# Rework of the final reduction: samples interleaved over partitions, the last two chunks finished bank by bank, and the output summed on the Vector engine

A Trainium2 kernel in raw Bass, reviewed for correctness before it was run.

## The reference

~~~python
import numpy as np
import jax
import jax.numpy as jnp
def _softmax(x, axis=-1):
    return jax.nn.softmax(x, axis=axis)
def _gelu(x):
    return jax.nn.gelu(x, approximate=True)
def _silu(x):
    return jax.nn.silu(x)
def _sigmoid(x):
    return jax.nn.sigmoid(x)
def _layernorm(x, axis=-1, eps=1e-05):
    m = jnp.mean(x, axis=axis, keepdims=True)
    v = jnp.var(x, axis=axis, keepdims=True)
    return (x - m) / jnp.sqrt(v + eps)
def _scatter_add(tgt, idx, src, axis=0):
    return tgt.at[idx].add(src)
def _segment_sum(src, seg, n):
    return jax.ops.segment_sum(src, seg, n)
kernel_name = 'mk_rec_standalone_d1_rec_r8_704400'
def setup_inputs(seed: int=0):
    np.random.seed(seed)
    _w = jnp.asarray
    def _rec_inputs():
        import jax
        import jax.numpy as jnp
        _rk = jax.random.key(seed)
        r_inputs = -0.00103678 + 1.00048 * jax.random.normal(jax.random.fold_in(_rk, 1), (512, 40, 16), jnp.float32)
        return r_inputs
    r_inputs = _rec_inputs()
    def _L0_rec_setup():
        import jax, jax.numpy as jnp
        import numpy as np
        B, M, D = (256, 40, 16)
        UNITS = [100, 100, 100]
        W_SCALE = 0.05
        key = jax.random.key(seed)
        ks = jax.random.split(key, 6)
        inputs = jax.random.normal(ks[0], (B, M, D), dtype=jnp.float32)
        W0 = jax.random.normal(ks[1], (M, M, UNITS[0]), dtype=jnp.float32) * W_SCALE
        W1 = jax.random.normal(ks[2], (M, UNITS[0], UNITS[1]), dtype=jnp.float32) * W_SCALE
        W2 = jax.random.normal(ks[3], (M, UNITS[1], UNITS[2]), dtype=jnp.float32) * W_SCALE
        b0 = jnp.zeros((UNITS[0],), dtype=jnp.float32)
        b1 = jnp.zeros((UNITS[1],), dtype=jnp.float32)
        b2 = jnp.zeros((UNITS[2],), dtype=jnp.float32)
        lin_w = jax.random.normal(ks[4], (sum(UNITS), 1), dtype=jnp.float32) * W_SCALE
        lin_b = jnp.zeros((1,), dtype=jnp.float32)
        return {'inputs': inputs, 'W0': W0, 'W1': W1, 'W2': W2, 'b0': b0, 'b1': b1, 'b2': b2, 'lin_w': lin_w, 'lin_b': lin_b}
    _L0_rec_all = _L0_rec_setup()
    _L0_rec_in = {k: v for k, v in _L0_rec_all.items() if k in ('W0', 'W1', 'W2', 'b0', 'b1', 'b2', 'lin_w', 'lin_b')}
    del _L0_rec_all
    return {'r_inputs': r_inputs, 'L0_rec_W0': _L0_rec_in['W0'], 'L0_rec_W1': _L0_rec_in['W1'], 'L0_rec_W2': _L0_rec_in['W2'], 'L0_rec_b0': _L0_rec_in['b0'], 'L0_rec_b1': _L0_rec_in['b1'], 'L0_rec_b2': _L0_rec_in['b2'], 'L0_rec_lin_w': _L0_rec_in['lin_w'], 'L0_rec_lin_b': _L0_rec_in['lin_b']}
def reference(r_inputs, L0_rec_W0, L0_rec_W1, L0_rec_W2, L0_rec_b0, L0_rec_b1, L0_rec_b2, L0_rec_lin_w, L0_rec_lin_b):
    import jax
    import jax.numpy as jnp
    def _L0_rec_ref(inputs, W0, W1, W2, b0, b1, b2, lin_w, lin_b):
        import jax, jax.numpy as jnp
        import numpy as np
        B, M, D = (256, 40, 16)
        UNITS = [100, 100, 100]
        W_SCALE = 0.05
        Ws = [W0, W1, W2]
        bs = [b0, b1, b2]
        base = inputs
        curr = base
        logit = []
        for Wk, bk in zip(Ws, bs):
            z = jnp.einsum('bid,bjd->bdij', base, curr)
            curr = jnp.einsum('bdij,ijh->bhd', z, Wk) + bk[None, :, None]
            logit.append(curr)
        pooled = jnp.sum(jnp.concatenate(logit, axis=1), axis=-1)
        out = pooled @ lin_w + lin_b
        return out
    y = _L0_rec_ref(r_inputs, L0_rec_W0, L0_rec_W1, L0_rec_W2, L0_rec_b0, L0_rec_b1, L0_rec_b2, L0_rec_lin_w, L0_rec_lin_b)
    return y
_drawn_inputs = setup_inputs
def setup_inputs(seed=0):
    import zlib
    import numpy as np
    out = dict(_drawn_inputs(seed))
    spreads = {'L0_rec_b0': (0.0, 0.1), 'L0_rec_b1': (0.0, 0.292), 'L0_rec_b2': (0.0, 0.294)}
    factors = {}
    for name, (base, spread) in spreads.items():
        noise = np.random.default_rng([zlib.crc32(name.encode()), seed]).standard_normal(out[name].shape)
        drawn = base * np.exp(spread * noise) if base else spread * noise
        out[name] = jnp.asarray(drawn.astype(out[name].dtype))
    for name, factor in factors.items():
        out[name] = (out[name] * factor).astype(out[name].dtype)
    return out
~~~

## The kernel before

This version passed the check below.

~~~python
from contextlib import ExitStack
import concourse.bass as bass
from concourse import mybir
B, M, D = 512, 40, 16
H = 100
F = M + 1
J = H + 1
T = 3
C = (F // 2 + 1) // T
P = F + 1
K = T * P
U = D // 2
N = 2 * B
NCH = U * C
SLOTS = 2 * C
BODY = 2 * C
PRODUCT_AT = C + 3
C1_AT = C + 2
SELECTED = 6
VP = 4
VG = 5
VK = 4
VROWS = VG * H // VK
VW = 8 * J
QT = 32
CONST_ROW = M // 4
GI = 5
LOWER = F // 2 + 1
UPPER = F - LOWER
NG = 5
GW = 1024
LAST = (F - 2 * GI * (NG - 1)) * J
W1_CUTS = (0, 1, 2, 3, 4, NG)
W1_ORDER = (4, 0, 1, 2, 3)
D_ORDER = (4, 0, 1, 2, 3)
UPPER_AT = (31, 36, 26, 21)
DR = 64
LEFT = 2 * (C - 1)
RIGHT = P + T - 1 + C - 1 - F
DW = LEFT + F + RIGHT
DB = 48
DS = 10
WC_CUTS = (0, 1, 3, 5, C)
WQ_CUTS = (0, 2, C)
PREP_CUTS = (0, 2, 4, C)
GATHER_AT = 7
GATHER = [(side, t, piece) for piece in range(len(WQ_CUTS) - 1) for side in range(2) for t in range(T)]
GATHER_SP = [g for g in GATHER if g[0] == 0] + [(1, 0, 0)]
LOW_AT = 64
SW = 128 + C - 1
WARM = 8
OR = 4
ON = B // OR
E_AT = 0
Z_AT = E_AT + DR
ZW = QT + VG
ROW_AT = Z_AT + VK * ZW
HOT_AT = ROW_AT + J
B2_AT = HOT_AT + QT
LB_AT = B2_AT + 1
LW_AT = LB_AT + 1
SMALL = LW_AT + OR
PT = 128
TILES = N // PT
BTS = B // PT
TP = 256
STATS = BTS * U
TPB = B // TP
def build(nc, xa, xw, w0_pairs, w1x, w2h, pick, small, ident, out):
    fp32, f32r = mybir.dt.float32, mybir.dt.float32r
    ALU, ACT = mybir.AluOpType, mybir.ActivationFunctionType
    with ExitStack() as ctx:
        def sb(name, shape, dt=fp32):
            return ctx.enter_context(nc.sbuf_tensor(name, shape, dt))
        def sem(name):
            return ctx.enter_context(nc.semaphore(name))
        z_high = sb("z_high", [128, SLOTS, N], f32r)
        z_low = sb("z_low", [128, SLOTS, N], f32r)
        xb_z = sb("xb_z", [128, C, N])
        x_a = sb("x_a", [128, 2, N])
        weights = sb("weights", [128, C, 4 * J], f32r)
        ident_sb = sb("ident_sb", [PT, PT])
        stats = sb("stats", [PT, STATS])
        pair_sb = sb("pair_sb", [128, 2 * C * J])
        w2_d = sb("w2_d", [128, VP * VW])
        w1_post = sb("w1_post", [128, (NG - 1) * GW + LAST])
        small_sb = sb("small_sb", [128, SMALL])
        pick_sb = sb("pick_sb", [128, SW])
        select_r = sb("select_r", [K, SW], f32r)
        v_rows = sb("v_rows", [128, J])
        v_sb = sb("v_sb", [J, DR])
        const_sb = sb("const_sb", [OR, 1])
        ones = sb("ones", [J, 2 * OR - 1])
        warm_sb = sb("warm_sb", [128, B], mybir.dt.bfloat16)
        acc = sb("acc", [J, N])
        out_sb = sb("out_sb", [OR, ON])
        spread = small_sb[:, E_AT:E_AT + DR]
        lw3 = small_sb[0:H, LW_AT:LW_AT + OR]
        lw2_row = small_sb[0:H, ROW_AT:ROW_AT + J]
        lw2_hot = small_sb[0:H, HOT_AT:HOT_AT + QT]
        b2 = small_sb[0:H, B2_AT:B2_AT + 1]
        linb = small_sb[0:OR, LB_AT:LB_AT + 1]
        w0_sides = pair_sb.ap().rearrange("p (c s j) -> p c s j", s=2, j=J)
        q_sides = pair_sb.ap().rearrange("p (s n) -> p s n", s=2)
        x_split = z_high[:, SLOTS - 1, :]
        c1_sb = w1_post[0:J, 0:N]
        c_sb = [w1_post[:, i * N:i * N + TILES * J].rearrange("p (t j) -> p t j", j=J) for i in range(2)]
        prod = w1_post[:, 2 * N:2 * N + TILES * J].rearrange("p (t j) -> p t j", j=J)
        prod_pairs = w1_post[:, 2 * N:2 * N + TILES * J].rearrange("p (d t j) -> p t d j", t=BTS, j=J)
        ps = [ctx.enter_context(nc.psum_tensor(f"ps{i}", [128, 2 * N], fp32)) for i in range(2)]
        c1_ps = [ps[i][:, 0:N] for i in range(2)]
        q_ps = [ps[i][:, N:2 * N] for i in range(2)]
        tiles_ps = [ps[i].ap().rearrange("p (t n) -> p t n", n=TP) for i in range(2)]
        sel_ps = (c1_ps[0],) + (c1_ps[1], q_ps[0]) * (SELECTED // 2 + 1)
        warm_ps = q_ps[1][:, 0:B]
        v_ps = q_ps[1][:, 0:J]
        vt_ps = q_ps[1][0:J, B:B + DR]
        const_ps = q_ps[1][0:OR, N - 1:N]
        d_ps = [q_ps[1][:, i * B:i * B + GI * J] for i in range(2)]
        out_ps = c1_ps[0][0:OR, 0:ON]
        d_dram = nc.dram_tensor("d_dram", [DR, DW * J], fp32, kind="Internal")
        xb_loaded = [sem(f"xb_loaded{c}") for c in range(C)]
        xa_first = sem("xa_first")
        xa_loaded = [sem(f"xa_loaded{i}") for i in range(2)]
        w0_loaded = [sem(f"w0_loaded{i}") for i in range(len(WC_CUTS) - 1)]
        w1_loaded = [sem(f"w1_loaded{i}") for i in range(len(W1_CUTS) - 1)]
        w1_last_upper = sem("w1_last_upper")
        w2_loaded = [sem(f"w2_loaded{i}") for i in range(VP)]
        small_loaded, pick_loaded = sem("small_loaded"), sem("pick_loaded")
        selected, selected_first = sem("selected"), sem("selected_first")
        formed_first = sem("formed_first")
        d_stored = sem("d_stored")
        dpair_loaded = [sem(f"dpair_loaded{i}") for i in range(len(WQ_CUTS) - 1)]
        out_stored = sem("out_stored")
        v_multiplied, v_rows_copied = sem("v_multiplied"), sem("v_rows_copied")
        v_turned, v_copied = sem("v_turned"), sem("v_copied")
        const_done = sem("const_done")
        const_copied, select_rounded = sem("const_copied"), sem("select_rounded")
        dgroup_done, dgroup_copied = sem("dgroup_done"), sem("dgroup_copied")
        dgroup_copied_dve = sem("dgroup_copied_dve")
        wc_sums, wc_highs, wc_ready = sem("wc_sums"), sem("wc_highs"), sem("wc_ready")
        wq_sums, wq_highs, wq_ready = sem("wq_sums"), sem("wq_highs"), sem("wq_ready")
        last_sums, last_highs, last_ready = sem("last_sums"), sem("last_highs"), sem("last_ready")
        cleared, filled, equals_cleared = sem("cleared"), sem("filled"), sem("equals_cleared")
        z_done, high_done, low_done = sem("z_done"), sem("high_done"), sem("low_done")
        c1_done, c1_copied = sem("c1_done"), sem("c1_copied")
        z_slots_free, q_psum_free = sem("z_slots_free"), sem("q_psum_free")
        xa_high, xa_split = sem("xa_high"), sem("xa_split")
        summed, summed_parts, ident_loaded = sem("summed"), sem("summed_parts"), sem("ident_loaded")
        half_done, half_copied = sem("half_done"), sem("half_copied")
        half_multiplied, half_summed = sem("half_multiplied"), sem("half_summed")
        total_done, out_ready = sem("total_done"), sem("out_ready")
        block = ctx.enter_context(nc.Block())
        def gather_d(eng, side, t, piece):
            c0 = max(WQ_CUTS[piece], 1 if side == 1 and t == 0 else 0)
            c1 = WQ_CUTS[piece + 1]
            a, b = LEFT - (C - 1) * t, LEFT + t + c0
            row, column, c_step = (a, b, 1) if side == 0 else (b, a, DW)
            src = bass.AP(tensor=d_dram, offset=(row * DW + column) * J,
                          ap=[[(DW + 1) * J, P], [c_step * J, c1 - c0], [1, J]])
            eng.dma_start(q_sides[P * t:P * (t + 1), side, c0 * J:c1 * J].rearrange("p (c j) -> p c j", j=J), src
                         ).then_inc(dpair_loaded[piece], 16)
        def store_d(eng, upper, column, first, n, rows):
            r0, r1 = rows
            eng.dma_start(d_dram[r0:r1, column * J:(column + n) * J],
                         w2_d[DR * upper + r0:DR * upper + r1, first * J:(first + n) * J]).then_inc(d_stored, 16)
        def weight(s, c0, c1):
            return weights[0:K, c0:c1, s * J:(s + 1) * J]
        def half_tiles(h):
            return slice(h * BTS, (h + 1) * BTS)
        @block.sync
        def _(sp):
            def load_xa(u, par):
                sp.dma_start(x_a[:, par, :], xa[:, bass.ds(u * N, N)]).then_inc(xa_loaded[par], 16)
            def load_first_xa(h, loaded):
                cols = slice(h * B, (h + 1) * B)
                sp.dma_start(x_a[:, 0, cols], xa[:, cols]).then_inc(loaded, 16)
            def load_xb(u, c):
                sp.dma_start(xb_z[:, c, :], xw[c:c + 128, bass.ds(u * N, N)]).then_inc(xb_loaded[c], 16)
            def load_w0(i):
                cols = slice(WC_CUTS[i] * 2 * J, WC_CUTS[i + 1] * 2 * J)
                sp.dma_start(pair_sb[:, cols], w0_pairs[:, cols]).then_inc(w0_loaded[i], 16)
            def load_w2(i):
                cols = slice(i * VW, (i + 1) * VW)
                sp.dma_start(w2_d[:, cols], w2h[:, cols]).then_inc(w2_loaded[i], 16)
            def load_w1(i):
                cols = slice(W1_CUTS[i] * GW, min(W1_CUTS[i + 1] * GW, (NG - 1) * GW + LAST))
                sp.dma_start(w1_post[:, cols], w1x[:, cols]).then_inc(w1_loaded[i], 16)
            def load_w1_half(first, n, loaded):
                cols = slice(W1_ORDER[-1] * GW + first, W1_ORDER[-1] * GW + first + n)
                sp.dma_start(w1_post[:, cols], w1x[:, cols]).then_inc(loaded, 16)
            load_first_xa(0, xa_first)
            load_first_xa(1, xa_loaded[0])
            load_w0(0)
            sp.dma_start(small_sb[:, :], small).then_inc(small_loaded, 16)
            for i in range(VP):
                load_w2(i)
            load_w0(1)
            for i in W1_ORDER[:-1]:
                load_w1(i)
            load_w1_half(0, GI * J, w1_loaded[W1_ORDER[-1]])
            load_w1_half(GI * J, GI * J, w1_last_upper)
            load_w0(2)
            load_w0(3)
            for c in range(SELECTED + 1, C):
                load_xb(0, c)
            sp.wait_ge(dgroup_copied, 1)
            store_d(sp, 0, LEFT + 4 * GI, 4 * GI, LOWER - 4 * GI, (8, 8 + DB))
            sp.wait_ge(dgroup_copied, 3)
            store_d(sp, 0, LEFT, 0, 2 * GI, (0, DB))
            store_d(sp, 1, LEFT + UPPER_AT[0], 0, 2 * GI, (DR - DB, DR))
            store_d(sp, 0, LEFT + F, 0, RIGHT, (32, DR))
            store_d(sp, 1, LEFT - 2 * GI, 0, 2 * GI, (0, 32))
            sp.wait_ge(dgroup_copied_dve, 1)
            store_d(sp, 0, LEFT + 2 * GI, 2 * GI, GI, (0, DB))
            store_d(sp, 1, LEFT + UPPER_AT[2], 2 * GI, GI, (DR - DB, DR))
            store_d(sp, 1, 0, 3 * GI - (LEFT - 2 * GI), LEFT - 2 * GI, (0, 32))
            sp.wait_ge(equals_cleared, 1)
            sp.wait_ge(d_stored, 16 * DS)
            for side, t, piece in GATHER:
                if (side, t, piece) in GATHER_SP:
                    gather_d(sp, side, t, piece)
            for piece in range(len(WQ_CUTS) - 1):
                sp.wait_ge(dpair_loaded[piece], 16 * sum(g[2] == piece for g in GATHER))
            load_xa(1, 1)
            for c in range(C):
                sp.wait_ge(low_done, c + 1)
                load_xb(1, c)
            sp.dma_start(ident_sb[:, :], ident).then_inc(ident_loaded, 16)
            with sp.Fori(0, U // 2 - 1) as it:
                for par in range(2):
                    u = it * 2 + (2 + par)
                    sp.wait_ge(z_done, (it * 2 + (1 + par)) * C)
                    load_xa(u, par)
                    for c in range(C):
                        sp.wait_ge(low_done, (it * 2 + (1 + par)) * C + (c + 1))
                        load_xb(u, c)
            sp.wait_ge(out_ready, 1)
            sp.dma_start(out.rearrange("o (p n) -> (o p) n", p=OR), out_sb[:, :]).then_inc(out_stored, 16)
            sp.wait_ge(out_stored, 16)
        @block.vector
        def _(dve):
            def form(it, m):
                u, c = divmod(m, C)
                dve.wait_ge(xa_loaded[u % 2], it * 16 + 16 * (u // 2 + 1))
                if m <= SELECTED:
                    dve.wait_ge(selected, m)
                    x_b = sel_ps[m][0:K, :]
                else:
                    dve.wait_ge(xb_loaded[c], it * 32 + 16 * (u + 1 if c > SELECTED else u))
                    x_b = xb_z[0:K, c, :]
                nc.vector.tensor_tensor(xb_z[0:K, c, :], x_a[0:K, u % 2, :], x_b, ALU.mult).then_inc(z_done, 1)
            def split(it, m):
                c = m % C
                dve.wait_ge(high_done, it * BODY + (m + 1))
                dve.wait_ge(z_slots_free, it * BODY + (m + 1))
                nc.vector.tensor_tensor(z_low[0:K, m % SLOTS, :], xb_z[0:K, c, :],
                                        z_high[0:K, m % SLOTS, :].bitcast(fp32), ALU.subtract).then_inc(low_done, 1)
            def first_product():
                dve.wait_ge(z_slots_free, SLOTS + C)
                dve.wait_ge(c1_copied, 1)
                nc.vector.tensor_tensor(acc[:, :], q_ps[0][0:J, :], c1_sb, ALU.mult).then_inc(q_psum_free, 1)
            def product(it, u):
                dve.wait_ge(z_slots_free, it * BODY + (SLOTS + C * (u + 1)))
                dve.wait_ge(c1_copied, it * 2 + (u + 1))
                dve.wait_ge(summed, it * 2 + u)
                nc.vector.tensor_tensor(prod, tiles_ps[u % 2][:, :, J:2 * J], c_sb[u % 2], ALU.mult
                                        ).then_inc(q_psum_free, 1)
            def last_product(h):
                dve.wait_ge(half_done, h + 1)
                dve.wait_ge(half_copied, h + 1)
                nc.vector.tensor_tensor(prod[:, half_tiles(h), :], tiles_ps[1][:, half_tiles(h), J:2 * J],
                                        c_sb[1][:, half_tiles(h), :], ALU.mult).then_inc(half_multiplied, 1)
                dve.wait_ge(half_multiplied, h + 1)
                first = BTS * (U - 2 + h)
                nc.vector.tensor_reduce(stats[:, first:first + BTS], prod[:, half_tiles(h), :],
                                        mybir.AxisListType.X, ALU.add).then_inc(half_summed, 1)
            def form_first(h):
                cols = slice(h * B, (h + 1) * B)
                dve.wait_ge(selected_first, h + 1)
                return nc.vector.tensor_tensor(xb_z[0:K, 0, cols], x_a[0:K, 0, cols], sel_ps[0][0:K, cols], ALU.mult)
            def split_x(h):
                cols = slice(h * B, (h + 1) * B)
                dve.wait_ge(xa_high, h + 1)
                nc.vector.tensor_tensor(x_split[LOW_AT:K, cols], x_a[LOW_AT:K, 0, cols],
                                        x_split[LOW_AT:K, cols].bitcast(fp32), ALU.subtract).then_inc(xa_split, 1)
            def copy_d(g):
                dve.wait_ge(dgroup_done, D_ORDER.index(g) + 1)
                nc.vector.tensor_copy(w2_d[:, g * GI * J:(g + 1) * GI * J], d_ps[D_ORDER.index(g) % 2]
                                      ).then_inc(dgroup_copied_dve, 1)
            def first_weights(i):
                c0, c1 = PREP_CUTS[i], PREP_CUTS[i + 1]
                pair = q_sides[0:K, :, c0 * J:c1 * J].rearrange("p s (c j) -> p s c j", j=J)
                dve.wait_ge(dpair_loaded[i], 16 * sum(g[2] == i for g in GATHER))
                nc.vector.tensor_tensor(pair[:, 0], pair[:, 0], pair[:, 1], ALU.add).then_inc(wq_sums, 1)
                dve.wait_ge(wq_sums, i + 1)
                nc.vector.tensor_copy(weight(1, c0, c1), pair[:, 0]).then_inc(wq_highs, 1)
                dve.wait_ge(wq_highs, i + 1)
                nc.vector.tensor_tensor(weight(3, c0, c1), pair[:, 0], weight(1, c0, c1).bitcast(fp32),
                                        ALU.subtract).then_inc(wq_ready, 1)
            def products(it, m0, m1):
                for m in range(m0, m1):
                    form(it, m)
                    if m == PRODUCT_AT:
                        first_product()
                    elif (m - PRODUCT_AT) % C == 0:
                        product(it, (m - PRODUCT_AT) // C)
                    if m > C:
                        split(it, m - 1)
            split_x(0)
            split_x(1)
            form_first(0).then_inc(formed_first, 1)
            form_first(1).then_inc(z_done, 1)
            form(0, 1)
            form(0, 2)
            split(0, 0)
            form(0, 3)
            split(0, 1)
            form(0, 4)
            split(0, 2)
            form(0, 5)
            copy_d(2)
            split(0, 3)
            form(0, 6)
            split(0, 4)
            split(0, 5)
            split(0, 6)
            first_weights(0)
            first_weights(1)
            products(0, C, 2 * C)
            with dve.Fori(0, NCH // BODY - 1) as it:
                products(it, BODY, 2 * BODY)
            split(0, NCH - 1)
            dve.wait_ge(summed, U - 1)
            last_product(0)
            last_product(1)
        @block.scalar
        def _(act):
            def round_high(it, m):
                act.wait_ge(z_done, it * BODY + (m + 1))
                act.wait_ge(z_slots_free, it * BODY + (m + 1))
                nc.scalar.activation(z_high[0:K, m % SLOTS, :], xb_z[0:K, m % C, :], ACT.Copy).then_inc(high_done, 1)
            def copy_first_c():
                act.wait_ge(c1_done, 1)
                nc.scalar.activation(c1_sb, c1_ps[0][0:J, :], ACT.Copy).then_inc(c1_copied, 1)
            def copy_c(u):
                act.wait_ge(z_slots_free, SLOTS + C * (u + 1))
                nc.scalar.activation(c_sb[u % 2], tiles_ps[u % 2][:, :, 0:J], ACT.Copy).then_inc(c1_copied, 1)
            def copy_last_c(h):
                act.wait_ge(half_done, h + 1)
                nc.scalar.activation(c_sb[1][:, half_tiles(h), :], tiles_ps[1][:, half_tiles(h), 0:J], ACT.Copy
                                     ).then_inc(half_copied, 1)
            def sum_product(u):
                act.wait_ge(q_psum_free, 2 + (u + 1))
                for t in range(BTS):
                    k = BTS * (u - 1) + t
                    nc.scalar.activation(prod_pairs[:, t], prod_pairs[:, t], ACT.Copy,
                                         accum_out=stats[:, k:k + 1]).then_inc(summed_parts, 1)
                act.wait_ge(summed_parts, BTS * u)
                act.sem_inc(summed, 1)
            def copy_d(g):
                rows, n = (2 * DR, GI * J) if g < NG - 1 else (DR, J)
                act.wait_ge(dgroup_done, D_ORDER.index(g) + 1)
                nc.scalar.activation(w2_d[0:rows, g * GI * J:g * GI * J + n], d_ps[D_ORDER.index(g) % 2][0:rows, 0:n],
                                     ACT.Copy).then_inc(dgroup_copied, 1)
            def cast_w0(i):
                act.wait_ge(wc_sums, i + 1)
                nc.scalar.activation(weight(0, WC_CUTS[i], WC_CUTS[i + 1]),
                                     w0_sides[0:K, WC_CUTS[i]:WC_CUTS[i + 1], 0, :], ACT.Copy).then_inc(wc_highs, 1)
            def round_xa(h, loaded):
                cols = slice(h * B, (h + 1) * B)
                act.wait_ge(loaded, 16)
                nc.scalar.activation(x_split[0:K, cols], x_a[0:K, 0, cols], ACT.Copy).then_inc(xa_high, 1)
            act.dma_start(pick_sb[:, :], pick).then_inc(pick_loaded, 16)
            round_xa(0, xa_first)
            act.wait_ge(pick_loaded, 16)
            nc.scalar.activation(select_r[:, :], pick_sb[0:K, :], ACT.Copy).then_inc(select_rounded, 1)
            round_xa(1, xa_loaded[0])
            cast_w0(0)
            act.wait_ge(formed_first, 1)
            round_high(0, 0)
            act.wait_ge(const_done, 1)
            nc.scalar.activation(const_sb[:, :], const_ps, ACT.Identity, bias=linb,
                                 scale=float(D)).then_inc(const_copied, 1)
            round_high(0, 1)
            round_high(0, 2)
            act.wait_ge(v_multiplied, 1)
            nc.scalar.activation(v_rows[:, :], v_ps, ACT.Copy).then_inc(v_rows_copied, 1)
            cast_w0(1)
            act.wait_ge(v_turned, 1)
            nc.scalar.activation(v_sb[:, :], vt_ps, ACT.Copy).then_inc(v_copied, 1)
            copy_d(4)
            copy_d(0)
            copy_d(1)
            round_high(0, 3)
            copy_d(3)
            act.wait_ge(dgroup_copied, 4)
            store_d(act, 0, LEFT + 3 * GI, 3 * GI, GI, (4, 4 + DB))
            store_d(act, 1, LEFT + UPPER_AT[3], 3 * GI, GI, (10, 10 + DB))
            cast_w0(2)
            cast_w0(3)
            round_high(0, 4)
            round_high(0, 5)
            round_high(0, 6)
            for m in range(C, BODY):
                if m == GATHER_AT:
                    act.wait_ge(equals_cleared, 1)
                    act.wait_ge(d_stored, 16 * DS)
                    for side, t, piece in GATHER:
                        if (side, t, piece) not in GATHER_SP:
                            gather_d(act, side, t, piece)
                if m == C:
                    act.wait_ge(z_done, C)
                    act.sem_inc(q_psum_free, 2)
                    act.sem_inc(summed, 1)
                if m == C1_AT:
                    copy_first_c()
                round_high(0, m)
            for m in range(BODY, NCH):
                if (m - C1_AT) % C == 0:
                    copy_c((m - C1_AT) // C)
                round_high(0, m)
                if (m - PRODUCT_AT) % C == 0:
                    sum_product((m - PRODUCT_AT) // C)
            copy_last_c(0)
            copy_last_c(1)
            act.wait_ge(total_done, 1)
            nc.scalar.activation(out_sb[:, :], out_ps, ACT.Identity, bias=const_sb[:, 0:1]).then_inc(out_ready, 1)
        @block.gpsimd
        def _(pool):
            nc.gpsimd.memset(ones[:, :], 0.0).then_inc(cleared, 1)
            pool.wait_ge(cleared, 1)
            nc.gpsimd.memset(ones[:, OR - 1:OR], 1.0)
            nc.gpsimd.memset(warm_sb[:, :], 0.0).then_inc(filled, 1)
            nc.gpsimd.sem_inc(z_slots_free, SLOTS)
            def sum_w0(i):
                pair = w0_sides[0:K, WC_CUTS[i]:WC_CUTS[i + 1], :, :]
                pool.wait_ge(w0_loaded[i], 16)
                nc.gpsimd.tensor_tensor(pair[:, :, 0, :], pair[:, :, 0, :], pair[:, :, 1, :],
                                        ALU.add).then_inc(wc_sums, 1)
            def low_w0(i):
                c0, c1 = WC_CUTS[i], WC_CUTS[i + 1]
                pool.wait_ge(wc_highs, i + 1)
                nc.gpsimd.tensor_tensor(weight(2, c0, c1), w0_sides[0:K, c0:c1, 0, :],
                                        weight(0, c0, c1).bitcast(fp32), ALU.subtract).then_inc(wc_ready, 1)
            sum_w0(0)
            low_w0(0)
            sum_w0(1)
            low_w0(1)
            sum_w0(2)
            sum_w0(3)
            low_w0(2)
            low_w0(3)
            pool.wait_ge(wc_ready, len(WC_CUTS) - 1)
            nc.gpsimd.memset(q_sides[0:P, 1, 0:J], 0.0).then_inc(equals_cleared, 1)
            pool.wait_ge(equals_cleared, 1)
            c0, c1 = PREP_CUTS[2], PREP_CUTS[3]
            pair = q_sides[0:K, :, c0 * J:c1 * J].rearrange("p s (c j) -> p s c j", j=J)
            pool.wait_ge(dpair_loaded[1], 16 * sum(g[2] == 1 for g in GATHER))
            nc.gpsimd.tensor_tensor(pair[:, 0], pair[:, 0], pair[:, 1], ALU.add).then_inc(last_sums, 1)
            pool.wait_ge(last_sums, 1)
            nc.gpsimd.tensor_copy(weight(1, c0, c1), pair[:, 0]).then_inc(last_highs, 1)
            pool.wait_ge(last_highs, 1)
            nc.gpsimd.tensor_tensor(weight(3, c0, c1), pair[:, 0], weight(1, c0, c1).bitcast(fp32),
                                    ALU.subtract).then_inc(last_ready, 1)
        @block.tensor
        def _(pe):
            def chunk_pass(bank, s, z, m, first, last):
                for h in range(2):
                    end = nc.tensor.matmul(bank[0:J, h * B:(h + 1) * B], weights[0:K, m, s * J:(s + 1) * J],
                                           z[0:K, m, h * B:(h + 1) * B],
                                           start=(m == 0 and first), stop=(m == C - 1 and last))
                return end
            def tile_pass(z, w, m, t, first=False):
                u, c = divmod(m, C)
                return nc.tensor.matmul(tiles_ps[u % 2][:, t, 0:2 * J], z[0:K, m % SLOTS, t * PT:(t + 1) * PT],
                                        weights[0:K, c, w * 2 * J:(w + 1) * 2 * J],
                                        start=first and c == 0 and t % TPB == 0, stop=c == C - 1 and z is z_low,
                                        skip_group_check=True)
            def pair_chunk(it, m):
                u, c = divmod(m, C)
                if c == 0:
                    pe.wait_ge(q_psum_free, it * 2 + (u + 1))
                pe.wait_ge(high_done, it * BODY + (m + 1))
                for t in range(TILES):
                    tile_pass(z_high, 0, m, t, True)
                for t in range(TILES):
                    tile_pass(z_high, 1, m, t)
                pe.wait_ge(low_done, it * BODY + (m + 1))
                for t in range(TILES):
                    last = tile_pass(z_low, 0, m, t)
                last.then_inc(z_slots_free, 1)
            def c1_chunk(m):
                if m in WC_CUTS[:-1]:
                    pe.wait_ge(wc_highs, WC_CUTS.index(m) + 1)
                pe.wait_ge(high_done, m + 1)
                chunk_pass(c1_ps[0], 0, z_high, m, True, False)
                pe.wait_ge(low_done, m + 1)
                chunk_pass(c1_ps[0], 0, z_low, m, False, False)
                if m in WC_CUTS[:-1]:
                    pe.wait_ge(wc_ready, WC_CUTS.index(m) + 1)
                last = chunk_pass(c1_ps[0], 2, z_high, m, False, True)
                if m == C - 1:
                    last.then_inc(c1_done, 1)
            def q_chunk(m):
                if m in PREP_CUTS[:2]:
                    pe.wait_ge(wq_highs, PREP_CUTS.index(m) + 1)
                if m == PREP_CUTS[2]:
                    pe.wait_ge(last_highs, 1)
                if m == 0:
                    pe.wait_ge(q_psum_free, 1)
                chunk_pass(q_ps[0], 1, z_high, m, True, False)
                chunk_pass(q_ps[0], 1, z_low, m, False, False)
                if m in PREP_CUTS[:2]:
                    pe.wait_ge(wq_ready, PREP_CUTS.index(m) + 1)
                if m == PREP_CUTS[2]:
                    pe.wait_ge(last_ready, 1)
                chunk_pass(q_ps[0], 3, z_high, m, False, True).then_inc(z_slots_free, 1)
            def select_half(m, h):
                cols = slice(h * B, (h + 1) * B)
                return nc.tensor.matmul(sel_ps[m][:, cols], select_r[:, m:m + 128], x_split[0:K, cols],
                                        start=True, stop=True)
            def select_first(h):
                pe.wait_ge(xa_split, h + 1)
                select_half(0, h).then_inc(selected_first, 1)
            def select_xb(m):
                if m > 2:
                    pe.wait_ge(z_done, m - 1)
                select_half(m, 0)
                select_half(m, 1).then_inc(selected, 1)
            def constant():
                nc.tensor.matmul(const_ps, lw3, b2, start=True, stop=True).then_inc(const_done, 1)
            def warm():
                nc.tensor.matmul(warm_ps, warm_sb[:, 0:128], warm_sb[:, :], start=True, stop=True)
            def v_piece(i):
                if i == 0:
                    pe.wait_ge(small_loaded, 16)
                    nc.tensor.matmul(v_ps[0:QT, :], lw2_hot, lw2_row, start=True, stop=False)
                pe.wait_ge(w2_loaded[i], 16)
                for n in range(2 * i, 2 * i + 2):
                    half, k = divmod(n, VK)
                    lw3_rows = Z_AT + k * ZW + VG * (1 - half)
                    for tile in range(4):
                        last = nc.tensor.matmul(v_ps[QT * tile:QT * (tile + 1), :],
                                                small_sb[0:VROWS, lw3_rows:lw3_rows + QT],
                                                w2_d[0:VROWS, (4 * n + tile) * J:(4 * n + tile + 1) * J],
                                                start=(n == 0 and tile > 0), stop=(n == 2 * VK - 1))
                if i == VP - 1:
                    last.then_inc(v_multiplied, 1)
            def turn_v():
                pe.wait_ge(v_rows_copied, 1)
                nc.tensor.matmul(vt_ps, v_rows[:, :], spread, start=True, stop=True).then_inc(v_turned, 1)
            def d_group(g):
                place = D_ORDER.index(g)
                d_bank = d_ps[place % 2]
                if place == 0:
                    pe.wait_ge(v_copied, 1)
                if place == 1:
                    pe.wait_ge(const_copied, 1)
                pe.wait_ge(w1_loaded[g], 16)
                if place > 1:
                    pe.wait_ge(dgroup_copied, place - 1)
                n = (GI if g < NG - 1 else 1) * J
                first = g * GW
                last = nc.tensor.matmul(d_bank[0:DR, 0:n], v_sb[:, :], w1_post[0:J, first:first + n],
                                        start=True, stop=True)
                if g == W1_ORDER[-1]:
                    pe.wait_ge(w1_last_upper, 16)
                if g < NG - 1:
                    last = nc.tensor.matmul(d_bank[DR:2 * DR, 0:n], v_sb[:, :],
                                            w1_post[0:J, first + n:first + 2 * n], start=True, stop=True)
                last.then_inc(dgroup_done, 1)
            pe.wait_ge(filled, 1)
            with pe.Fori(0, WARM):
                warm()
            pe.wait_ge(select_rounded, 1)
            select_first(0)
            select_first(1)
            select_xb(1)
            select_xb(2)
            v_piece(0)
            constant()
            pe.wait_ge(wc_highs, 1)
            pe.wait_ge(high_done, 1)
            chunk_pass(c1_ps[0], 0, z_high, 0, True, False)
            pe.wait_ge(wc_ready, 1)
            chunk_pass(c1_ps[0], 2, z_high, 0, False, False)
            select_xb(3)
            v_piece(1)
            v_piece(2)
            v_piece(3)
            select_xb(4)
            turn_v()
            pe.wait_ge(low_done, 1)
            chunk_pass(c1_ps[0], 0, z_low, 0, False, False)
            d_group(4)
            d_group(0)
            d_group(1)
            select_xb(5)
            d_group(2)
            d_group(3)
            select_xb(6)
            for m in range(1, C):
                c1_chunk(m)
            for m in range(C):
                q_chunk(m)
            with pe.Fori(0, U // 2 - 1) as it:
                for m in range(C, C + BODY):
                    pair_chunk(it, m)
            for m in range(NCH - C, NCH - 1):
                pair_chunk(0, m)
            pe.wait_ge(q_psum_free, 2 + (U - 1))
            for i in range(2 * OR):
                k = i % OR
                nc.tensor.matmul(out_ps, ones[:, OR - 1 - k:2 * OR - 1 - k], acc[:, i * ON:(i + 1) * ON],
                                 start=(i == 0), stop=False)
            pe.wait_ge(ident_loaded, 16)
            pe.wait_ge(summed, U - 1)
            def add_sums(k, last):
                return nc.tensor.matmul(out_ps, stats[:, BTS * k:BTS * (k + 1)], ident_sb[:, :], start=False, stop=last)
            for k in range(U - 2):
                add_sums(k, False)
            pe.wait_ge(high_done, NCH)
            pe.wait_ge(low_done, NCH)
            for h in range(2):
                for t in range(h * BTS, (h + 1) * BTS):
                    tile_pass(z_high, 0, NCH - 1, t)
                    tile_pass(z_high, 1, NCH - 1, t)
                    last = tile_pass(z_low, 0, NCH - 1, t)
                last.then_inc(half_done, 1)
            for h in range(2):
                pe.wait_ge(half_summed, h + 1)
                last = add_sums(U - 2 + h, h == 1)
            last.then_inc(total_done, 1)
def kernel(r_inputs, L0_rec_W0, L0_rec_W1, L0_rec_W2, L0_rec_b0, L0_rec_b1, L0_rec_b2, L0_rec_lin_w, L0_rec_lin_b):
    import numpy as np
    import concourse.bacc as bacc
    from concourse.bass_utils import run_bass_kernel_spmd
    x, w0, w1, w2, b0, b1, b2, lw, lb = (np.asarray(a) for a in (
        r_inputs, L0_rec_W0, L0_rec_W1, L0_rec_W2, L0_rec_b0, L0_rec_b1, L0_rec_b2, L0_rec_lin_w, L0_rec_lin_b))
    f = x.dtype
    xt = np.ones((F, D * B), f)
    xt[:M] = x.transpose(1, 2, 0).reshape(M, D * B)
    r = np.arange(K)
    t, p = r // P, r % P
    real = p < F
    a = (p - (C - 1) * t) % F
    xa = np.zeros((128, D * B), f)
    xa[:K][real] = xt[a[real]]
    xw = np.ascontiguousarray(xt[np.arange(SW) % F])
    full = np.zeros((F, F, J), f)
    full[:M, :M, :H] = w0
    full[M, M, :H] = b0
    full[M, M, H] = 1
    w0_pairs = np.zeros((128, C, 2, J), f)
    for c in range(C):
        b = (r + c) % F
        w0_pairs[:K, c, 0] = full[a, b]
        w0_pairs[:K, c, 1] = full[b, a]
    w0_pairs[:P, 0, 1] = 0
    w0_pairs[:K][~real] = 0
    w1f = np.zeros((128, F, J), f)
    w1f[:H, :M, :H] = w1.transpose(2, 0, 1)
    w1f[:H, M, H] = b1
    w1f[H, M, :H] = lw[:H, 0]
    w1x = np.zeros((128, (NG - 1) * GW + LAST), f)
    for g in range(NG):
        groups = [np.arange(g * GI, min((g + 1) * GI, LOWER)), np.arange(UPPER_AT[g], UPPER_AT[g] + GI) if g < NG - 1 else []]
        part = w1f[:, np.concatenate(groups).astype(int)].reshape(128, -1)
        w1x[:, g * GW:g * GW + part.shape[1]] = part
    w2j = np.zeros((M, H, J), f)
    w2j[:, :, :H] = w2.transpose(0, 2, 1)
    w2h = np.zeros((128, 2, VK, 4, J), f)
    w2h[:VROWS] = w2j.reshape(2, 4, VK, VROWS, J).transpose(3, 0, 2, 1, 4)
    w2h = w2h.reshape(128, VP * VW)
    small = np.zeros((128, SMALL), f)
    feature = (np.arange(DR) - LEFT) % F
    home = np.where(feature < M, QT * (feature // VG % 4) + VG * (feature // (4 * VG)) + feature % VG, CONST_ROW)
    small[home, E_AT + np.arange(DR)] = 1
    rows = np.arange(VG * H)
    small[rows % VROWS, Z_AT + rows // VROWS * ZW + VG + rows // H] = lw[2 * H + rows % H, 0]
    small[0, ROW_AT:ROW_AT + H] = lw[H:2 * H, 0]
    small[0, ROW_AT + H] = 1
    small[0, HOT_AT + CONST_ROW] = 1
    small[:H, B2_AT] = b2
    small[:OR, LB_AT] = lb[0]
    small[:H, LW_AT:] = lw[2 * H:]
    pick = np.zeros((128, SW), f)
    for first in (0, 2 * P):
        pick[first:first + F] = a[first:first + F, None] == np.arange(SW) % F
    arrays = {
        "xa": xa, "xw": xw, "w0_pairs": w0_pairs.reshape(128, 2 * C * J), "w1x": w1x,
        "w2h": w2h, "pick": pick, "small": small, "ident": np.eye(PT, dtype=f),
    }
    nc = bacc.Bacc("TRN2", target_bir_lowering=False, num_devices=1)
    args = {n: nc.dram_tensor(n, v.shape, mybir.dt.from_np(v.dtype), kind="ExternalInput").ap()
            for n, v in arrays.items()}
    out = nc.dram_tensor("out", (1, B), mybir.dt.float32, kind="ExternalOutput").ap()
    build(nc, out=out, **args)
    r = run_bass_kernel_spmd(nc, [arrays], core_ids=[0])
    return r.results[0]["out"].reshape(B, 1)
~~~

## The change

The change shortens the kernel's tail. The batch is permuted on the host so that tile t, partition p holds sample 4p+t; the answer then comes out as a [128, 4] tile, and the identity-matrix transposes disappear. The last two chunks are run bank by bank, so the copy, product and row sum of one PSUM bank overlap the matmuls of the next. All partial sums meet in a small `sums` tile, which one Vector reduction folds into the output.

~~~diff
--- before.py
+++ after.py
@@ -63,11 +63,11 @@
 PT = 128
 TILES = N // PT
 BTS = B // PT
 TP = 256
-STATS = BTS * U
+STATS = BTS * (U - 2)
 TPB = B // TP
-def build(nc, xa, xw, w0_pairs, w1x, w2h, pick, small, ident, out):
+def build(nc, xa, xw, w0_pairs, w1x, w2h, pick, small, out):
     fp32, f32r = mybir.dt.float32, mybir.dt.float32r
     ALU, ACT = mybir.AluOpType, mybir.ActivationFunctionType
     with ExitStack() as ctx:
         def sb(name, shape, dt=fp32):
@@ -78,29 +78,29 @@
         z_low = sb("z_low", [128, SLOTS, N], f32r)
         xb_z = sb("xb_z", [128, C, N])
         x_a = sb("x_a", [128, 2, N])
         weights = sb("weights", [128, C, 4 * J], f32r)
-        ident_sb = sb("ident_sb", [PT, PT])
         stats = sb("stats", [PT, STATS])
+        sums = sb("sums", [PT, 4 * BTS])
         pair_sb = sb("pair_sb", [128, 2 * C * J])
         w2_d = sb("w2_d", [128, VP * VW])
         w1_post = sb("w1_post", [128, (NG - 1) * GW + LAST])
         small_sb = sb("small_sb", [128, SMALL])
         pick_sb = sb("pick_sb", [128, SW])
         select_r = sb("select_r", [K, SW], f32r)
         v_rows = sb("v_rows", [128, J])
         v_sb = sb("v_sb", [J, DR])
-        const_sb = sb("const_sb", [OR, 1])
-        ones = sb("ones", [J, 2 * OR - 1])
+        const_sb = sb("const_sb", [1, BTS])
+        ones = sb("ones", [J, PT])
         warm_sb = sb("warm_sb", [128, B], mybir.dt.bfloat16)
         acc = sb("acc", [J, N])
-        out_sb = sb("out_sb", [OR, ON])
+        out_sb = sb("out_sb", [PT, BTS])
         spread = small_sb[:, E_AT:E_AT + DR]
         lw3 = small_sb[0:H, LW_AT:LW_AT + OR]
         lw2_row = small_sb[0:H, ROW_AT:ROW_AT + J]
         lw2_hot = small_sb[0:H, HOT_AT:HOT_AT + QT]
         b2 = small_sb[0:H, B2_AT:B2_AT + 1]
-        linb = small_sb[0:OR, LB_AT:LB_AT + 1]
+        linb = small_sb[0:1, LB_AT:LB_AT + 1]
         w0_sides = pair_sb.ap().rearrange("p (c s j) -> p c s j", s=2, j=J)
         q_sides = pair_sb.ap().rearrange("p (s n) -> p s n", s=2)
         x_split = z_high[:, SLOTS - 1, :]
         c1_sb = w1_post[0:J, 0:N]
@@ -114,11 +114,11 @@
         sel_ps = (c1_ps[0],) + (c1_ps[1], q_ps[0]) * (SELECTED // 2 + 1)
         warm_ps = q_ps[1][:, 0:B]
         v_ps = q_ps[1][:, 0:J]
         vt_ps = q_ps[1][0:J, B:B + DR]
-        const_ps = q_ps[1][0:OR, N - 1:N]
+        const_ps = q_ps[1][0:1, N - BTS:N]
         d_ps = [q_ps[1][:, i * B:i * B + GI * J] for i in range(2)]
-        out_ps = c1_ps[0][0:OR, 0:ON]
+        out_ps = c1_ps[0][:, 0:BTS]
         d_dram = nc.dram_tensor("d_dram", [DR, DW * J], fp32, kind="Internal")
         xb_loaded = [sem(f"xb_loaded{c}") for c in range(C)]
         xa_first = sem("xa_first")
         xa_loaded = [sem(f"xa_loaded{i}") for i in range(2)]
@@ -140,17 +140,18 @@
         dgroup_copied_dve = sem("dgroup_copied_dve")
         wc_sums, wc_highs, wc_ready = sem("wc_sums"), sem("wc_highs"), sem("wc_ready")
         wq_sums, wq_highs, wq_ready = sem("wq_sums"), sem("wq_highs"), sem("wq_ready")
         last_sums, last_highs, last_ready = sem("last_sums"), sem("last_highs"), sem("last_ready")
-        cleared, filled, equals_cleared = sem("cleared"), sem("filled"), sem("equals_cleared")
+        filled, equals_cleared = sem("filled"), sem("equals_cleared")
         z_done, high_done, low_done = sem("z_done"), sem("high_done"), sem("low_done")
         c1_done, c1_copied = sem("c1_done"), sem("c1_copied")
         z_slots_free, q_psum_free = sem("z_slots_free"), sem("q_psum_free")
         xa_high, xa_split = sem("xa_high"), sem("xa_split")
-        summed, summed_parts, ident_loaded = sem("summed"), sem("summed_parts"), sem("ident_loaded")
-        half_done, half_copied = sem("half_done"), sem("half_copied")
-        half_multiplied, half_summed = sem("half_multiplied"), sem("half_summed")
-        total_done, out_ready = sem("total_done"), sem("out_ready")
+        summed, summed_parts = sem("summed"), sem("summed_parts")
+        bank_done, bank_copied = sem("bank_done"), sem("bank_copied")
+        bank_multiplied, bank_summed = sem("bank_multiplied"), sem("bank_summed")
+        acc_folded, stats_folded = sem("acc_folded"), sem("stats_folded")
+        total_done, total_copied, out_ready = sem("total_done"), sem("total_copied"), sem("out_ready")
         block = ctx.enter_context(nc.Block())
         def gather_d(eng, side, t, piece):
             c0 = max(WQ_CUTS[piece], 1 if side == 1 and t == 0 else 0)
             c1 = WQ_CUTS[piece + 1]
@@ -165,10 +166,10 @@
             eng.dma_start(d_dram[r0:r1, column * J:(column + n) * J],
                          w2_d[DR * upper + r0:DR * upper + r1, first * J:(first + n) * J]).then_inc(d_stored, 16)
         def weight(s, c0, c1):
             return weights[0:K, c0:c1, s * J:(s + 1) * J]
-        def half_tiles(h):
-            return slice(h * BTS, (h + 1) * BTS)
+        def bank_tiles(k):
+            return slice(k * TPB, (k + 1) * TPB)
         @block.sync
         def _(sp):
             def load_xa(u, par):
                 sp.dma_start(x_a[:, par, :], xa[:, bass.ds(u * N, N)]).then_inc(xa_loaded[par], 16)
@@ -225,9 +226,8 @@
             load_xa(1, 1)
             for c in range(C):
                 sp.wait_ge(low_done, c + 1)
                 load_xb(1, c)
-            sp.dma_start(ident_sb[:, :], ident).then_inc(ident_loaded, 16)
             with sp.Fori(0, U // 2 - 1) as it:
                 for par in range(2):
                     u = it * 2 + (2 + par)
                     sp.wait_ge(z_done, (it * 2 + (1 + par)) * C)
@@ -235,9 +235,9 @@
                     for c in range(C):
                         sp.wait_ge(low_done, (it * 2 + (1 + par)) * C + (c + 1))
                         load_xb(u, c)
             sp.wait_ge(out_ready, 1)
-            sp.dma_start(out.rearrange("o (p n) -> (o p) n", p=OR), out_sb[:, :]).then_inc(out_stored, 16)
+            sp.dma_start(out.rearrange("o (p t) -> (o p) t", p=PT), out_sb[:, :]).then_inc(out_stored, 16)
             sp.wait_ge(out_stored, 16)
         @block.vector
         def _(dve):
             def form(it, m):
@@ -265,17 +265,22 @@
                 dve.wait_ge(c1_copied, it * 2 + (u + 1))
                 dve.wait_ge(summed, it * 2 + u)
                 nc.vector.tensor_tensor(prod, tiles_ps[u % 2][:, :, J:2 * J], c_sb[u % 2], ALU.mult
                                         ).then_inc(q_psum_free, 1)
-            def last_product(h):
-                dve.wait_ge(half_done, h + 1)
-                dve.wait_ge(half_copied, h + 1)
-                nc.vector.tensor_tensor(prod[:, half_tiles(h), :], tiles_ps[1][:, half_tiles(h), J:2 * J],
-                                        c_sb[1][:, half_tiles(h), :], ALU.mult).then_inc(half_multiplied, 1)
-                dve.wait_ge(half_multiplied, h + 1)
-                first = BTS * (U - 2 + h)
-                nc.vector.tensor_reduce(stats[:, first:first + BTS], prod[:, half_tiles(h), :],
-                                        mybir.AxisListType.X, ALU.add).then_inc(half_summed, 1)
+            def fold():
+                dve.wait_ge(q_psum_free, 3)
+                nc.vector.tensor_tensor(acc[:, 0:B], acc[:, 0:B], acc[:, B:N], ALU.add).then_inc(acc_folded, 1)
+                dve.wait_ge(summed, U - 1)
+                nc.vector.tensor_reduce(sums[:, 0:BTS], stats.ap().rearrange("p (u t) -> p t u", t=BTS),
+                                        mybir.AxisListType.X, ALU.add).then_inc(stats_folded, 1)
+            def last_product(k):
+                dve.wait_ge(bank_done, k + 1)
+                dve.wait_ge(bank_copied, k + 1)
+                nc.vector.tensor_tensor(prod[:, bank_tiles(k), :], tiles_ps[1][:, bank_tiles(k), J:2 * J],
+                                        c_sb[1][:, bank_tiles(k), :], ALU.mult).then_inc(bank_multiplied, 1)
+                dve.wait_ge(bank_multiplied, k + 1)
+                nc.vector.tensor_reduce(sums[:, BTS + k * TPB:BTS + (k + 1) * TPB], prod[:, bank_tiles(k), :],
+                                        mybir.AxisListType.X, ALU.add).then_inc(bank_summed, 1)
             def form_first(h):
                 cols = slice(h * B, (h + 1) * B)
                 dve.wait_ge(selected_first, h + 1)
                 return nc.vector.tensor_tensor(xb_z[0:K, 0, cols], x_a[0:K, 0, cols], sel_ps[0][0:K, cols], ALU.mult)
@@ -330,11 +335,16 @@
             products(0, C, 2 * C)
             with dve.Fori(0, NCH // BODY - 1) as it:
                 products(it, BODY, 2 * BODY)
             split(0, NCH - 1)
-            dve.wait_ge(summed, U - 1)
-            last_product(0)
-            last_product(1)
+            fold()
+            for k in range(TILES // TPB):
+                last_product(k)
+            dve.wait_ge(total_copied, 1)
+            dve.wait_ge(stats_folded, 1)
+            dve.wait_ge(bank_summed, TILES // TPB)
+            nc.vector.tensor_reduce(out_sb[:, :], sums.ap().rearrange("p (k t) -> p t k", t=BTS),
+                                    mybir.AxisListType.X, ALU.add).then_inc(out_ready, 1)
         @block.scalar
         def _(act):
             def round_high(it, m):
                 act.wait_ge(z_done, it * BODY + (m + 1))
@@ -345,12 +355,12 @@
                 nc.scalar.activation(c1_sb, c1_ps[0][0:J, :], ACT.Copy).then_inc(c1_copied, 1)
             def copy_c(u):
                 act.wait_ge(z_slots_free, SLOTS + C * (u + 1))
                 nc.scalar.activation(c_sb[u % 2], tiles_ps[u % 2][:, :, 0:J], ACT.Copy).then_inc(c1_copied, 1)
-            def copy_last_c(h):
-                act.wait_ge(half_done, h + 1)
-                nc.scalar.activation(c_sb[1][:, half_tiles(h), :], tiles_ps[1][:, half_tiles(h), 0:J], ACT.Copy
-                                     ).then_inc(half_copied, 1)
+            def copy_last_c(k):
+                act.wait_ge(bank_done, k + 1)
+                nc.scalar.activation(c_sb[1][:, bank_tiles(k), :], tiles_ps[1][:, bank_tiles(k), 0:J], ACT.Copy
+                                     ).then_inc(bank_copied, 1)
             def sum_product(u):
                 act.wait_ge(q_psum_free, 2 + (u + 1))
                 for t in range(BTS):
                     k = BTS * (u - 1) + t
@@ -421,17 +431,15 @@
                     copy_c((m - C1_AT) // C)
                 round_high(0, m)
                 if (m - PRODUCT_AT) % C == 0:
                     sum_product((m - PRODUCT_AT) // C)
-            copy_last_c(0)
-            copy_last_c(1)
+            for k in range(TILES // TPB):
+                copy_last_c(k)
             act.wait_ge(total_done, 1)
-            nc.scalar.activation(out_sb[:, :], out_ps, ACT.Identity, bias=const_sb[:, 0:1]).then_inc(out_ready, 1)
+            nc.scalar.activation(sums[:, 3 * BTS:4 * BTS], out_ps, ACT.Copy).then_inc(total_copied, 1)
         @block.gpsimd
         def _(pool):
-            nc.gpsimd.memset(ones[:, :], 0.0).then_inc(cleared, 1)
-            pool.wait_ge(cleared, 1)
-            nc.gpsimd.memset(ones[:, OR - 1:OR], 1.0)
+            nc.gpsimd.memset(ones[:, :], 1.0)
             nc.gpsimd.memset(warm_sb[:, :], 0.0).then_inc(filled, 1)
             nc.gpsimd.sem_inc(z_slots_free, SLOTS)
             def sum_w0(i):
                 pair = w0_sides[0:K, WC_CUTS[i]:WC_CUTS[i + 1], :, :]
@@ -528,9 +536,9 @@
                     pe.wait_ge(z_done, m - 1)
                 select_half(m, 0)
                 select_half(m, 1).then_inc(selected, 1)
             def constant():
-                nc.tensor.matmul(const_ps, lw3, b2, start=True, stop=True).then_inc(const_done, 1)
+                nc.tensor.matmul(const_ps, b2, lw3, start=True, stop=True).then_inc(const_done, 1)
             def warm():
                 nc.tensor.matmul(warm_ps, warm_sb[:, 0:128], warm_sb[:, :], start=True, stop=True)
             def v_piece(i):
                 if i == 0:
@@ -606,32 +614,25 @@
                 q_chunk(m)
             with pe.Fori(0, U // 2 - 1) as it:
                 for m in range(C, C + BODY):
                     pair_chunk(it, m)
-            for m in range(NCH - C, NCH - 1):
+            for m in range(NCH - C, NCH - 2):
                 pair_chunk(0, m)
-            pe.wait_ge(q_psum_free, 2 + (U - 1))
-            for i in range(2 * OR):
-                k = i % OR
-                nc.tensor.matmul(out_ps, ones[:, OR - 1 - k:2 * OR - 1 - k], acc[:, i * ON:(i + 1) * ON],
-                                 start=(i == 0), stop=False)
-            pe.wait_ge(ident_loaded, 16)
-            pe.wait_ge(summed, U - 1)
-            def add_sums(k, last):
-                return nc.tensor.matmul(out_ps, stats[:, BTS * k:BTS * (k + 1)], ident_sb[:, :], start=False, stop=last)
-            for k in range(U - 2):
-                add_sums(k, False)
             pe.wait_ge(high_done, NCH)
             pe.wait_ge(low_done, NCH)
-            for h in range(2):
-                for t in range(h * BTS, (h + 1) * BTS):
-                    tile_pass(z_high, 0, NCH - 1, t)
-                    tile_pass(z_high, 1, NCH - 1, t)
-                    last = tile_pass(z_low, 0, NCH - 1, t)
-                last.then_inc(half_done, 1)
-            for h in range(2):
-                pe.wait_ge(half_summed, h + 1)
-                last = add_sums(U - 2 + h, h == 1)
+            for k in range(TILES // TPB):
+                for t in range(k * TPB, (k + 1) * TPB):
+                    for m in range(NCH - 2, NCH):
+                        tile_pass(z_high, 0, m, t)
+                        tile_pass(z_high, 1, m, t)
+                        last = tile_pass(z_low, 0, m, t)
+                last.then_inc(bank_done, 1)
+            pe.wait_ge(q_psum_free, 2 + (U - 1))
+            nc.tensor.matmul(out_ps, ones[0:1, :], const_sb[:, :], start=True, stop=False, skip_group_check=True)
+            pe.wait_ge(acc_folded, 1)
+            for t in range(BTS):
+                last = nc.tensor.matmul(out_ps[:, t:t + 1], acc[:, t * PT:(t + 1) * PT], ones[:, 0:1],
+                                        start=False, stop=True, skip_group_check=True)
             last.then_inc(total_done, 1)
 def kernel(r_inputs, L0_rec_W0, L0_rec_W1, L0_rec_W2, L0_rec_b0, L0_rec_b1, L0_rec_b2, L0_rec_lin_w, L0_rec_lin_b):
     import numpy as np
     import concourse.bacc as bacc
@@ -639,9 +640,9 @@
     x, w0, w1, w2, b0, b1, b2, lw, lb = (np.asarray(a) for a in (
         r_inputs, L0_rec_W0, L0_rec_W1, L0_rec_W2, L0_rec_b0, L0_rec_b1, L0_rec_b2, L0_rec_lin_w, L0_rec_lin_b))
     f = x.dtype
     xt = np.ones((F, D * B), f)
-    xt[:M] = x.transpose(1, 2, 0).reshape(M, D * B)
+    xt[:M] = x.transpose(1, 2, 0).reshape(M, D, PT, BTS).transpose(0, 1, 3, 2).reshape(M, D * B)
     r = np.arange(K)
     t, p = r // P, r % P
     real = p < F
     a = (p - (C - 1) * t) % F
@@ -689,9 +690,9 @@
     for first in (0, 2 * P):
         pick[first:first + F] = a[first:first + F, None] == np.arange(SW) % F
     arrays = {
         "xa": xa, "xw": xw, "w0_pairs": w0_pairs.reshape(128, 2 * C * J), "w1x": w1x,
-        "w2h": w2h, "pick": pick, "small": small, "ident": np.eye(PT, dtype=f),
+        "w2h": w2h, "pick": pick, "small": small,
     }
     nc = bacc.Bacc("TRN2", target_bir_lowering=False, num_devices=1)
     args = {n: nc.dram_tensor(n, v.shape, mybir.dt.from_np(v.dtype), kind="ExternalInput").ap()
             for n, v in arrays.items()}
~~~

## The check

The check is the build for the chip, then a run in the instruction-level simulator with its race detector on. The run must end, and the outputs must be finite and agree with the reference within bounds. The ways it can end:

A. it passes
B. a data race: two accesses to the same memory (SBUF, PSUM or DRAM) that nothing orders, a PSUM bank conflict among them
C. a semaphore race: a wait that different increments can meet, or an increment or clear that is not ordered with a wait and can change what the wait sees
D. deadlock or hang: instructions wait on each other for ever, whether the build finds the cycle, the simulator stops, or the run times out
E. NaN or inf turns up in an output or on the way
F. wrong values: finite, but they differ from the reference by more than the check allows
G. a read of memory that was never written or still holds another tile's data, or an access out of bounds
H. the build refuses the kernel: no space, an operand or instruction that the hardware rules do not allow, or a check of the builder such as low-precision accumulation
I. the chip stops the program with an error

## The review, before the run

**PSUM in the tail.** `ps[1]` holds eight 256-column tiles, two per bank, and `bank_tiles(k)` selects exactly bank k.
- TensorE finishes bank k with chunks 54 and 55 and increments `bank_done`. ScalarE copies after `bank_done, k + 1`, and VectorE multiplies after `bank_copied, k + 1`. No two engines are in one bank together.
- `out_ps` is bank 0 of `ps[0]`. Its last readers are `copy_c(6)` and `product(6)`. `q_psum_free` counts 2 (ScalarE) + 1 (`first_product`) + 6 = 9, and `pe.wait_ge(q_psum_free, 2 + (U - 1))` waits for 9. `product(6)` itself waited on `c1_copied`.
- The constant matmul has `start=True` over [128, 4], so it clears the bank's bits and sets those of columns 0..3. The four `start=False` matmuls then add to it.
- `const_ps` now takes columns 1020..1023 of `q_ps[1]`. `d_ps[1]` ends at 1016 and tile 7 ends at 969 (`ps[1]` column 1993), so nothing overlaps.

**Semaphore counts.**
- The last `z_slots_free` increment is now at m=53. The largest wait is 63 (`copy_c(6)`, `product(6)`), which is 14 + 49 chunks, so the missing increment is not needed.
- `high_done` and `low_done` both reach 56. `round_high(55)` and `split(55)` need only `z_slots_free` 56, so TensorE's earlier wait on `NCH` closes no cycle.
- `summed` is 1 + 6 = 7 = `U - 1`, and ScalarE reaches it before `round_high(53)`.
- `bank_multiplied` and `bank_summed` reach 4. `acc_folded`, `stats_folded`, `total_copied` and `total_done` are each raised once.
- In the tail TensorE needs VectorE for `low_done`, `q_psum_free` and `acc_folded`, all raised before VectorE waits on any bank. ScalarE waits on `total_done`, and VectorE waits on `total_copied` last. There is no deadlock.
- `dve.wait_ge(q_psum_free, 3)` is met by `first_product`. ScalarE's increment of 2 comes before it through `c1_copied`, so the third count is unambiguous.

**SBUF reuse.**
- `last_product` overwrites `prod` after `fold` has waited for `summed` 7, so ScalarE's in-place sums are done.
- `c_sb[1]` was last read by `product(5)`. TensorE waited for `q_psum_free` 8 at chunk 49, so `bank_done` carries that order to ScalarE.
- Chunks 54 and 55 occupy z slots 12 and 13, and no later chunk reuses them.
- `fold` writes `acc[:, 0:B]` exactly over its first input. TensorE reads it after `acc_folded`.
- `ones` has no increment of its own. The later Pool memset raises `filled`, the same ordering the passing version used for its second memset.
- `const_sb` was ordered for TensorE by `const_copied` in `d_group(0)`.

**Indices and layout.**
- `stats` has 24 columns, and `sum_product(1..6)` writes 0..23.
- In `sums`, 0..3 are the folded stats, 4..11 are tiles d*4+t of the last pair, and 12..15 are `out_ps`. The view `p (k t) -> p t k` sums the right four entries for each t, and every column is written.
- The host permutation puts sample 4p+t at column 128t+p. It is applied to `xt`, which feeds both `xa` and `xw`. The store `o (p t) -> (o p) t` inverts it.
- `fold` adds the two d halves of pair 0. The matmul of `acc[:, t*128:...]` against a column of ones gives the sum over j on partition p.

**Constant.** `b2` is now stationary, [100, 1], and `lw3` moves, [100, 4] with four equal columns. Scale 16 plus `linb` on one partition gives four equal constants. The K=1 matmul against `ones[0:1, :]` spreads them over 128 partitions.

**Space.** The small tiles shrink by about 480 bytes per partition, and there is one more semaphore than before. No use of the removed names remains.

**Least trusted place.** This is the final group in `out_ps`: one wide `start=True` K=1 matmul, then single-column accumulations with `skip_group_check`. The bit rules support it, and fp32 matmuls on a one-column moving operand were already in use.

A 89%, B 3%, C 1%, D 1%, E 1%, F 2%, G 1%, H 2%, I 0%.

Forecast: A

## The result

The version passed the check. It also gave the right result on a Trainium2 chip.

## Why

No earlier try and no run with a part left out is shown, so the explanation rests on the code and one clean pass. Every "would" below is a slip that was not run.

**The last pair, bank by bank.** Tiles in `ps[1]` are 256 columns wide, so `TPB` = 2 tiles fill one 512-column bank. TensorE runs chunks 54 and 55 for both tiles of bank k and then increments `bank_done`. ScalarE waits on `bank_done, k + 1`, and VectorE waits on `bank_copied, k + 1`. At any moment the three engines are in different banks. Signalling after every tile would have let ScalarE read one half of a bank while TensorE wrote the other. The Trainium skill's page "PSUM — Partial Sum Buffer" counts that as a collision even at disjoint columns.

**Accumulation into `ps[1]`.** The `start` flag needs `c == 0`. Chunks 54 and 55 have c = 5 and 6, so they add to what chunks 49 to 53 left, whichever way the tile and chunk loops are nested.

**The output group in `out_ps`.** This is bank 0 of `ps[0]`, last read by `copy_c(6)` and `product(6)`. `pe.wait_ge(q_psum_free, 2 + (U - 1))` waits for 9 = 2 + 1 + 6, and `product(6)` had itself waited for the seventh `c1_copied`. The constant matmul carries `start=True` over all four columns, and the four column matmuls carry `start=False`. With `start=True` on the column matmuls, each would overwrite its column and drop the constant. Without it on the first, stale data of pair 6 could be added.

**Counts after the removed increment.** `z_slots_free` now ends at 14 + 7 + 47 = 68, and its largest wait is 63. TensorE's wait for `high_done` and `low_done` at 56 comes before chunks 54 and 55. It closes no cycle, because `round_high(55)` and `split(0, NCH - 1)` need `z_slots_free` of only 56, and the 63 that `copy_c(6)` and `product(6)` ask for ahead of them is reached with chunk 48.

**No cycle in the tail.** In VectorE's code `fold()` comes before `last_product` and before `dve.wait_ge(total_copied, 1)`. TensorE waits on `acc_folded` only after the fourth `bank_done`, and ScalarE waits on `total_done` after its four copies. Had `fold()` stood after the wait on `total_copied`, VectorE would wait for ScalarE, ScalarE for TensorE, and TensorE for `acc_folded`.

**Same-engine reads on VectorE.** `fold` reads `acc` behind `q_psum_free, 3`. Each row sum waits on `bank_multiplied`. The last reduction waits on `stats_folded` and on `bank_summed` at 4. In the tail `prod` is overwritten only after `summed` reached 7 = `U - 1`, when ScalarE's in-place sums are over.

**Layout.** `reshape(M, D, PT, BTS).transpose(0, 1, 3, 2)` puts sample 4p + t at column 128t + p. It feeds both `xa` and `xw` through `xt`. The store `"o (p t) -> (o p) t"` undoes it. In `sums`, columns 0–3, 4–7, 8–11 and 12–15 each hold four values indexed by t, all written, so `"p (k t) -> p t k"` adds matching entries. Leaving the host permutation out would give finite values in the wrong rows.

**Constant.** `const_ps` sits at columns 1020 to 1023, while `d_ps[1]` ends at column 1016. `lw3` has four equal columns, so all four constants agree.

The evidence does not give the size of the numeric error, nor whether the tail became faster.

## On a chip

A simulator pass leaves open whether PSUM accumulate bits and bank timing on silicon match the model; the Trainium skill's page "PSUM — Partial Sum Buffer" says bits and data persist from earlier kernels and that collisions are not arbitrated. By the code, `out_ps` opens with `start=True` and the tail hands over whole banks, so neither should bite. The stated chip run gave the right result, though one run does not cover every timing.

## The review in hindsight

The forecast was right. The deciding step was the count for the reused bank: "`pe.wait_ge(q_psum_free, 2 + (U - 1))` waits for 9", joined to the note that `product(6)` had already waited on `c1_copied`. That closed the race on `out_ps`.

Equally useful was checking that the dropped `z_slots_free` increment was not needed, by setting the largest wait, 63, against what is still raised. The tail's deadlock argument rests on code order, with `acc_folded` raised before VectorE waits on any bank, and it holds.

The place named as least trusted, the final group with one wide start and single-column additions, was fairly chosen and held. For `c_sb[1]` the review took the longer route through TensorE. ScalarE's own wait in `sum_product(6)` for `q_psum_free` at 9 gives the order directly. That is a shorter proof, not an error.

## What to carry to other kernels

When a tail is cut into finer pieces, make the hand-over unit a whole PSUM bank, and recount every semaphore whose last increments moved or vanished against its largest remaining wait. When several matmuls share one bank and quadrant for an output, let only the first there carry the start flag, and have it cover every partition and column where the others must add to its values. When a host permutation replaces an on-chip transpose, follow one sample from the input column to the output store.
